# A change to a kernel

A Trainium2 kernel in Tile. Each change is traced through the code before it is run; then its result is given, and at the end why.

## The inputs

From the reference program:

~~~python
kernel_name = 'mk_adj_preln_d2_adj_512_bb5bd6'
~~~

The reference program's inputs, by name, type and shape:

~~~text
x: float32 [64, 256, 512]
adj: float32 [64, 256, 256]
L0_gnn_Wq_w: float32 [512, 512]
L0_gnn_Wq_b: float32 [512]
L0_gnn_Wk_w: float32 [512, 512]
L0_gnn_Wk_b: float32 [512]
L0_gnn_Wv_w: float32 [512, 512]
L0_gnn_Wv_b: float32 [512]
L1_gnn_W: float32 [512, 512]
L1_gnn_b: float32 [512]
~~~

## The kernel

This version passes the check below.

~~~python
from contextlib import ExitStack
import concourse.bass as bass
import concourse.tile as tile
from concourse import mybir
from concourse.bass import ts
from concourse.masks import make_identity
from concourse._compat import with_exitstack
F32 = mybir.dt.float32
AF = mybir.ActivationFunctionType
ALU = mybir.AluOpType
AX = mybir.AxisListType
@with_exitstack
def kernel_body(
    ctx: ExitStack,
    tc: tile.TileContext,
    x: bass.AP,
    adj: bass.AP,
    wq: bass.AP,
    bq: bass.AP,
    wk: bass.AP,
    bk: bass.AP,
    wv: bass.AP,
    bv: bass.AP,
    w1: bass.AP,
    b1: bass.AP,
    out: bass.AP,
):
    nc = tc.nc
    P = 128
    B, N, D = x.shape
    G = 2
    NP = B // G
    NB = N // P
    Q = 32
    NQ = P // Q
    TB = G * NB
    NT = G * N
    DC = D // P
    HD = D // 2
    EPS = 1e-5
    A11, A12, A22, S1, S2, S3, S4 = range(7)
    const = ctx.enter_context(tc.tile_pool(name="const", bufs=1))
    xp = ctx.enter_context(tc.tile_pool(name="xp", bufs=2))
    hp = ctx.enter_context(tc.tile_pool(name="hp", bufs=3))
    ap = ctx.enter_context(tc.tile_pool(name="ap", bufs=2))
    p1 = ctx.enter_context(tc.tile_pool(name="p1", bufs=1))
    p2 = ctx.enter_context(tc.tile_pool(name="p2", bufs=2))
    sm = ctx.enter_context(tc.tile_pool(name="sm", bufs=4))
    dr = ctx.enter_context(tc.tile_pool(name="dr", bufs=2, space=bass.MemoryType.DRAM))
    ps_m = ctx.enter_context(tc.tile_pool(name="ps_m", bufs=6, space=bass.MemoryType.PSUM))
    ps_k = ctx.enter_context(tc.tile_pool(name="ps_k", bufs=1, space=bass.MemoryType.PSUM))
    x_tiles, a_tiles, q_tiles = {}, {}, {}
    sub, add, mult = ALU.subtract, ALU.add, ALU.mult
    def of_graph(tile_, g):
        return tile_.rearrange("p (nb g) k -> p g nb k", g=G)[:, g]
    def in_dram(t, p, g):
        return t[G * p + g].rearrange("(nb p) k -> p nb k", p=P)
    def load_x(p):
        x_tiles[p] = xp.tile([P, TB, D], F32, tag="x", name=f"x_{p}")
        for g in range(G):
            nc.sync.dma_start(of_graph(x_tiles[p], g), in_dram(x, p, g))
    feats = {}
    def load_features(p):
        feats[p] = hp.tile([P, TB, D], F32, tag="h", name=f"h_a{p}")
        for g in range(G):
            nc.sync.dma_start(of_graph(feats[p], g), in_dram(x, p, g))
    def load_a(p):
        a_tiles[p] = ap.tile([P, TB, N], F32, tag="a", name=f"a_{p}")
        for g in range(G):
            nc.sync.dma_start(of_graph(a_tiles[p], g), in_dram(adj, p, g))
    def load_blocks(p):
        q_tiles[p] = p1.tile([P, NB, G * N // Q, Q], F32, tag="aq", name=f"aq_{p}")
        blocks = adj[G * p : G * p + G].rearrange(
            "g (j c) (kt i r) -> i c kt (g j) r", c=Q, i=NQ, r=Q
        )
        for i in range(NQ):
            nc.sync.dma_start(q_tiles[p][i * Q : (i + 1) * Q], blocks[i])
    wk_rows = p1.tile([P, DC, D], F32, tag="gT", name="wk_rows")
    wq_w1 = p1.tile([P, 7, 2, HD], F32, tag="yS", name="wq_w1")
    wq_rows = wq_w1[:, 0:DC].rearrange("p c h d -> p c (h d)")
    w1_21 = wq_w1[:, DC]
    wv_rows = p2.tile([P, DC, D], F32, tag="hT", name="wv_rows")
    w1_set = const.tile([P, 7, 2, HD], F32, tag="w1", name="w1_set")
    b_qk = const.tile([P, 2, DC], F32, tag="b_qk", name="b_qk")
    bqT, bkT = b_qk[:, 0], b_qk[:, 1]
    b1_all = const.tile([P, D], F32, tag="b1", name="b1_all")
    nc.gpsimd.dma_start(bqT, bq.rearrange("(c p) -> p c", p=P))
    nc.gpsimd.dma_start(bkT, bk.rearrange("(c p) -> p c", p=P))
    for half in range(2):
        cols = slice(half * HD, (half + 1) * HD)
        nc.sync.dma_start(
            wk_rows[:, :, cols], wk[:, cols].rearrange("(c p) d -> p c d", p=P)
        )
        nc.scalar.dma_start(
            wq_rows[:, :, cols], wq[:, cols].rearrange("(c p) d -> p c d", p=P)
        )
    load_features(0)
    load_a(0)
    nc.sync.dma_start(wv_rows, wv.rearrange("(c p) d -> p c d", p=P))
    load_features(1)
    load_a(1)
    def load_the_rest():
        load_features(2)
        spread_degrees(0)
        load_blocks(0)
        load_x(0)
        load_x(1)
        w1_view = w1.rearrange("(j t p) (i f) -> i j p t f", p=P, t=2, f=HD)
        nc.sync.dma_start(w1_set[:, A11], w1_view[0, 0])
        nc.sync.dma_start(w1_set[:, A12], w1_view[0, 1])
        nc.sync.dma_start(w1_21, w1_view[1, 0])
        nc.sync.dma_start(w1_set[:, A22], w1_view[1, 1])
        nc.sync.dma_start(b1_all, b1.partition_broadcast(P))
    ident = const.tile([P, P], F32, tag="ident", name="ident")
    make_identity(nc, ident)
    ones_sq = const.tile([P, P], F32, tag="ones_sq", name="ones_sq")
    nc.gpsimd.memset(ones_sq, 1.0)
    minus_half = const.tile([P, TB], F32, tag="mhalf", name="minus_half")
    nc.gpsimd.memset(minus_half, -0.5)
    m_set = const.tile([P, 7, 2, HD], F32, tag="m", name="m_set")
    v_set = const.tile([P, 7, 2, HD], F32, tag="wv", name="v_set")
    gb = const.tile([P, DC], F32, tag="gb", name="gb")
    c_all = ps_k.tile([P, D], F32, tag="c", name="c_all")
    b1_row = ps_k.tile([P, D], F32, tag="b1_row", name="b1_row")
    s0 = const.tile([P, 1], F32, tag="s0", name="s0")
    def weight_sums(w, w21, eng=nc.vector):
        eng.tensor_tensor(w[:, S1], w21, w[:, A22], add)
        eng.tensor_tensor(w[:, S2], w[:, S1], w[:, A11], sub)
        eng.tensor_tensor(w[:, S3], w[:, A11], w21, sub)
        eng.tensor_tensor(w[:, S4], w[:, A12], w[:, S2], sub)
    def half_of(w, w21, i, j):
        return w21 if (i, j) == (1, 0) else w[:, (A11, A12, None, A22)[2 * i + j]]
    def run_in():
        pm = ps_m.tile([P, P], F32, tag="pm", name="pm_run_in")
        for _ in range(7):
            nc.tensor.matmul(pm, ones_sq, ones_sq, start=True, stop=True)
    def merge_query_key():
        m21 = p1.tile([P, 2, HD], F32, tag="A1", name="m21")
        for half, dcs in ((0, (0, 1)), (1, (0, 1)), (0, (2, 3)), (1, (2, 3))):
            for dc in dcs:
                pm = ps_m.tile([P, HD], F32, tag="pm", name=f"pm_mT_{dc}_{half}")
                for oc in range(DC):
                    nc.tensor.matmul(
                        pm,
                        wq_rows[:, oc, ts(dc, P)],
                        wk_rows[:, oc, ts(half, HD)],
                        start=oc == 0,
                        stop=oc == DC - 1,
                    )
                copy = nc.scalar.copy if dc < 2 else nc.vector.tensor_copy
                copy(half_of(m_set, m21, half, dc // 2)[:, dc % 2, :], pm)
        weight_sums(m_set, m21)
    def weighted_rows(w, b, tag):
        acc = p1.tile([P, D], F32, tag=tag, name=f"wr_{tag}")
        nc.vector.tensor_scalar(acc, w[:, 0, :], b[:, 0:1], None, mult)
        for oc in range(1, DC):
            last = nc.vector.scalar_tensor_tensor(
                acc, w[:, oc, :], b[:, oc : oc + 1], acc, mult, add
            )
        return acc, last.ins
    def bias_products():
        bb = const.tile([P, DC], F32, tag="bb", name="bb")
        nc.vector.tensor_tensor(bb, bqT, bkT, mult)
        bs = const.tile([P, 1], F32, tag="bs", name="bs")
        nc.vector.tensor_reduce(bs, bb, AX.X, add)
        g_rows, last = weighted_rows(wk_rows, bqT, "A0")
        return bs, g_rows, last
    def bias_terms(bs, g_rows):
        pc = ps_m.tile([P, DC + 1], F32, tag="pm", name="pc_gb")
        for dc in range(DC):
            nc.tensor.matmul(
                pc[:, dc : dc + 1], g_rows[:, ts(dc, P)], ones_sq[:, 0:1], start=True, stop=True
            )
        nc.tensor.matmul(pc[:, DC : DC + 1], ones_sq, bs, start=True, stop=True)
        nc.vector.tensor_copy(gb, pc[:, 0:DC])
        nc.vector.tensor_copy(s0, pc[:, DC : DC + 1])
    def query_row(c_rows):
        nc.tensor.matmul(c_all, ones_sq, c_rows, start=True, stop=True)
    def transpose_value_weight():
        v21 = p1.tile([P, 2, HD], F32, tag="U3", name="v21")
        for dc in range(DC):
            pt = ps_m.tile([P, DC, P], F32, tag="pm", name=f"pt_wv_{dc}")
            for oc in range(DC):
                nc.tensor.transpose(pt[:, oc, :], wv_rows[:, oc, ts(dc, P)], ident)
            flat = pt.rearrange("p c o -> p (c o)")
            for half in range(2):
                nc.scalar.copy(
                    half_of(v_set, v21, half, dc // 2)[:, dc % 2, :], flat[:, ts(half, HD)]
                )
        return v21
    norms, deg, ds, terms, blocks, hTs, parts, second, sides = ({} for _ in range(9))
    flats, gTs, query_parts, weights, row_sums, turned, wTs, weight_parts, value_parts, aTs = (
        {} for _ in range(10)
    )
    node_parts = {}
    measured, offsets = [], []
    def inverse_root(src, plus, name, tag="ir_r"):
        s = sm.tile([P, TB], F32, tag="ir_s", name=f"irs_{name}")
        nc.gpsimd.tensor_scalar(s, src, plus, None, add)
        r = sm.tile([P, TB], F32, tag=tag, name=f"irr_{name}")
        nc.gpsimd.tensor_tensor(r, s, minus_half, ALU.pow)
        return r
    def scale_offset(xt, name, order, scale=None):
        mv = sm.tile([P, TB, 2], F32, tag="mv", name=f"mv_{name}")
        for t in order:
            st = sm.tile([P, 6], F32, tag="st", name=f"st_{name}_{t}")
            nc.vector.bn_stats(st, xt[:, t, :])
            last = nc.vector.bn_aggr(mv[:, t, :], st)
        measured.append(last.ins)
        rd = inverse_root(mv[:, :, 1], EPS, name)
        if scale is not None:
            rs = sm.tile([P, TB], F32, tag="rs", name=f"rs_{name}")
            nc.gpsimd.tensor_tensor(rs, rd, scale, mult)
            rd = rs
        nm = sm.tile([P, TB], F32, tag="nm", name=f"nm_{name}")
        nc.gpsimd.tensor_scalar(nm, mv[:, :, 0], -1.0, None, mult)
        nb = sm.tile([P, TB], F32, tag="nb", name=f"nb_{name}")
        offsets.append(nc.gpsimd.tensor_tensor(nb, nm, rd, mult).ins)
        return rd, nb
    def normed(h, xt, rd, nb):
        for t in range(TB):
            nc.scalar.activation(
                h[:, t, :],
                xt[:, t, :],
                AF.Relu,
                bias=nb[:, t : t + 1],
                scale=rd[:, t : t + 1],
            )
    def measure(p):
        norms[p] = scale_offset(feats[p], f"a{p}", range(TB))
    def norm_features(p):
        normed(feats[p], feats[p], *norms[p])
    def measure_again(p):
        norms[p] = scale_offset(x_tiles[p], f"b{p}", (2, 3, 0, 1), deg[p][0])
    def claim(p):
        second[p] = hp.tile([P, TB, D], F32, tag="h", name=f"h_b{p}")
    def second_norm(p):
        normed(second[p], x_tiles[p], *norms[p])
    def degrees(p):
        sums = sm.tile([P, TB], F32, tag="deg", name=f"deg_{p}")
        nc.vector.tensor_reduce(sums, a_tiles[p], AX.X, add)
        d = inverse_root(sums, 1.0, f"d{p}", "d")
        flats[p] = dr.tile([NT], F32, tag="drow", name=f"dflat_{p}")
        nc.sync.dma_start(flats[p].rearrange("(t p) -> p t", p=P), d)
        deg[p] = d, None
    def spread_degrees(p):
        row = p1.tile([P, NT], F32, tag="drow", name=f"drow_{p}")
        nc.sync.dma_start(row, flats[p].partition_broadcast(P))
        deg[p] = deg[p][0], row
    def weigh_degrees(p):
        a, (d, row) = a_tiles[p], deg[p]
        s = sm.tile([P, TB], F32, tag="s", name=f"s_{p}")
        scratch = p1.tile([P, N], F32, tag="ad", name=f"ad_{p}")
        row_of = row.rearrange("p (nb g q) -> p g nb q", g=G, q=P)
        for t in range(TB):
            nc.vector.scalar_tensor_tensor(
                scratch.rearrange("p (nb q) -> p nb q", q=P),
                a[:, t, :].rearrange("p (nb q) -> p nb q", q=P),
                1.0,
                row_of[:, t % G],
                mult,
                mult,
                accum_out=s[:, t : t + 1],
            )
        nc.vector.tensor_tensor(s, s, d, add)
        ds[p] = sm.tile([P, TB], F32, tag="ds", name=f"ds_{p}")
        nc.vector.tensor_tensor(ds[p], s, d, mult)
    def add_graph_bias(p):
        xt = x_tiles[p]
        for t in range(TB):
            nc.vector.scalar_tensor_tensor(
                xt[:, t, :], b1_row, ds[p][:, t : t + 1], xt[:, t, :], mult, add
            )
    def find_terms(p):
        acc = sm.tile([P, TB], F32, tag="ka", name=f"ka_{p}")
        scratch = p1.tile([P, D], F32, tag="gS", name=f"hc_{p}")
        for t in range(TB):
            nc.vector.scalar_tensor_tensor(
                scratch, feats[p][:, t, :], 1.0, c_all, mult, mult, accum_out=acc[:, t : t + 1]
            )
        terms[p] = sm.tile([P, TB], F32, tag="ks", name=f"ks_{p}")
        nc.vector.tensor_scalar(terms[p], acc, s0[:, 0:1], None, add)
    def turn_blocks(p):
        blocks[p] = p1.tile([P, TB, D], F32, tag="hq", name=f"hq_{p}")
        for t in range(TB):
            nc.vector.transpose(blocks[p][:, t, :], feats[p][:, t, :])
    def transpose_features(p):
        hTs[p] = p2.tile([P, DC, NT], F32, tag="hT", name=f"hT_{p}")
        for t in range(TB):
            pt = ps_m.tile([P, DC, P], F32, tag="pm", name=f"pt_h_{p}_{t}")
            for dc in range(DC):
                nc.tensor.transpose(pt[:, dc, :], feats[p][:, t, ts(dc, P)], ident)
            nc.scalar.copy(hTs[p][:, :, ts(t, P)], pt)
    def move(p, first, last):
        if first == 0:
            hTs[p] = p2.tile([P, DC, NT], F32, tag="hT", name=f"hT_{p}")
        src = blocks[p].rearrange("p t (dc j c) -> p j dc t c", j=NQ, c=Q)
        dst = hTs[p].rearrange("p dc (t i c) -> p i dc t c", i=NQ, c=Q)
        for n in range(first, last):
            i, j = n // NQ, n % NQ
            nc.scalar.copy(dst[j * Q : (j + 1) * Q, i], src[i * Q : (i + 1) * Q, j])
    def left_sums(eng, parts_, s, steps=(0, 1)):
        a11, a12, a21, a22 = parts_
        s1, s2, s4 = (s[:, i] for i in range(3))
        if 0 in steps:
            eng.tensor_tensor(s1, a21, a22, add)
            last = eng.tensor_tensor(s2, s1, a11, sub)
        if 1 in steps:
            eng.tensor_tensor(a21, a11, a21, sub)
            last = eng.tensor_tensor(s4, a12, s2, sub)
        if eng is nc.gpsimd:
            read(last)
        return a11, a12, a22, s1, s2, a21, s4
    def right_sums(eng, parts_, t):
        b11, b12, b21, b22 = parts_
        t1, t2, t4 = (t[:, i] for i in range(3))
        eng.tensor_tensor(t1, b12, b11, sub)
        eng.tensor_tensor(t2, b22, t1, sub)
        eng.tensor_tensor(b12, b22, b12, sub)
        last = eng.tensor_tensor(t4, b21, t2, sub)
        if eng is nc.gpsimd:
            read(last)
        return b11, b21, b22, t1, t2, b12, t4
    def halves(tile_):
        return [tile_[:, 2 * i : 2 * i + 2, ts(n, N)] for i in range(2) for n in range(2)]
    def find_feature_sums(p):
        hS = p1.tile([P, 3, 2, N], F32, tag="hS", name=f"hS_{p}")
        parts[p] = right_sums(nc.vector if p < 2 else nc.gpsimd, halves(hTs[p]), hS)
    def find_query_sums(p):
        gS = p1.tile([P, 3, 2, N], F32, tag="gS", name=f"gS_{p}")
        a11, a21, a12, a22 = halves(gTs[p])
        query_parts[p] = left_sums(nc.vector, (a11, a12, a21, a22), gS)
    def scale_weights(p, eng=None):
        rs = sm.tile([P, TB], F32, tag="rsum", name=f"rsum_{p}")
        nc.vector.reciprocal(rs, row_sums[p])
        for t in range(TB):
            row = weights[p][:, t // G, t % G]
            if eng:
                eng.tensor_scalar(row, row, rs[:, t : t + 1], None, mult)
            else:
                nc.scalar.mul(row, row, rs[:, t : t + 1])
    def turn_weights(p):
        turned[p] = p1.tile([P, NB, G, NB, P], F32, tag="gS", name=f"eq_{p}")
        for qb in range(NB):
            nc.vector.transpose(
                turned[p][:, qb].rearrange("p g kb k -> p (g kb k)"),
                weights[p][:, qb].rearrange("p g kb k -> p (g kb k)"),
            )
    def move_weights(p, first, last, eng=None):
        if first == 0:
            wTs[p] = p1.tile([P, NB, G, NB, P], F32, tag="wT", name=f"wT_{p}")
        src = turned[p].rearrange("p qb g kb (j c) -> p j (qb g kb) c", c=Q)
        dst = wTs[p].rearrange("p qb g kb (i c) -> p i (qb g kb) c", c=Q)
        for n in range(first, last):
            i, j = n // NQ, n % NQ
            copy = eng.tensor_copy if eng else nc.scalar.copy
            copy(dst[j * Q : (j + 1) * Q, i], src[i * Q : (i + 1) * Q, j])
    def find_weight_sums(p):
        wS = p1.tile([P, 3, G, P], F32, tag="wS", name=f"wS_{p}")
        quarters = [wTs[p][:, qb, :, kb, :] for qb in range(NB) for kb in range(NB)]
        weight_parts[p] = left_sums(nc.gpsimd, quarters, wS)
    def find_value_sums(p):
        b11, b21, b22, t1, t2, t3, t4 = value_parts[p]
        nc.gpsimd.tensor_tensor(t2, b22, t1, sub)
        read(nc.gpsimd.tensor_tensor(t4, b21, t2, sub))
    last_sums = []
    def turn_adjacency(p):
        if p < NP - 1:
            aTs[p] = p1.tile([P, NB, G, N], F32, tag="aT", name=f"aT_{p}")
        else:
            place = p2.tile([P, DC, NT], F32, tag="hT", name=f"aT_{p}")
            aTs[p] = place[:, 0:NB].rearrange("p nb (g q) -> p nb g q", g=G)
            last_sums.append(place[:, NB:DC].rearrange("p c (t g k) -> p (c t) g k", g=G, k=P))
        for kt in range(NB):
            nc.vector.transpose(
                aTs[p][:, kt].rearrange("p g q -> p (g q)"),
                q_tiles[p][:, kt].rearrange("p j r -> p (j r)"),
            )
        if p + 1 < NP:
            load_blocks(p + 1)
    def find_adjacency_sums(p):
        aT = aTs[p]
        for kt in (1, 0):
            diag = aT[:, kt, :, ts(kt, P)]
            nc.gpsimd.tensor_tensor(
                diag, diag, ident.unsqueeze(1).broadcast_to([P, G, P]), add
            )
        if p < NP - 1:
            aS = p1.tile([P, 3, G, P], F32, tag="aS", name=f"aS_{p}")
        else:
            aS = last_sums[0]
        quarters = [aT[:, j, :, ts(i, P)] for j in range(2) for i in range(2)]
        sides[p] = right_sums(nc.gpsimd, quarters, aS)
    node_sums = {}
    def find_node_sums(p, steps=(0, 1)):
        h = second[p]
        if 0 in steps:
            node_sums[p] = p1.tile([P, 3, G, HD], F32, tag="hbS", name=f"hbS_{p}")
        quarters = [h[:, j * G : j * G + G, ts(i, HD)] for i in range(2) for j in range(2)]
        eng = nc.gpsimd if p < NP - 2 else nc.vector
        node_parts[p] = left_sums(eng, quarters, node_sums[p], steps)
    def add_value_bias(p):
        nc.gpsimd.dma_start(
            x_tiles[p],
            bv.partition_broadcast(P).unsqueeze(1).broadcast_to([P, TB, D]),
            accum_op=add,
        )
    v = const.tile([P, TB, D], F32, tag="v", name="v")
    last_product = [None]
    last_read = {}
    def in_order(*args, **kwargs):
        with tc.issue_after(last_product[0]) if last_product[0] else ExitStack():
            last_product[0] = nc.tensor.matmul(*args, **kwargs).ins
    def read(ins):
        last_read[ins.ins.engine] = ins.ins
        return ins
    def temp(tag, name):
        return p1.tile([P, 2, HD], F32, tag=tag, name=f"{tag}_{name}")
    def products(name, shape, left_of, right_of, inner):
        banks = {}
        def product(bank, left, right, start=False):
            if start:
                banks[bank] = ps_m.tile(shape, F32, tag="pm", name=f"pm_{name}_{bank}")
            for r in range(2):
                for k in range(inner):
                    in_order(
                        banks[bank][:, r],
                        left_of(left, r, k),
                        right_of(right, r, k),
                        start=start and r == 0 and k == 0,
                        stop=r == 1 and k == inner - 1,
                        skip_group_check=True,
                    )
            return banks[bank]
        return product
    def query_stage(p):
        b11, b21, b22, t1, t2, t3, t4 = parts[p]
        gT = p1.tile([P, DC, NT], F32, tag="gT", name=f"gT_{p}")
        gTs[p] = gT
        product = products(
            f"g_{p}",
            [P, 2, HD],
            lambda w, r, k: m_set[:, w, k, ts(r, P)],
            lambda part, r, k: part[:, k, :],
            2,
        )
        a, u2, u3 = (temp(tag, f"g{p}") for tag in ("A1", "U2", "U3"))
        pm = {}
        def bias(i, r):
            return gb[:, 2 * i + r : 2 * i + r + 1]
        def block(i, n):
            return gT[:, 2 * i : 2 * i + 2, ts(n, N)]
        def corner(i, n, bank, more):
            for r in range(2):
                read(
                    nc.vector.scalar_tensor_tensor(
                        block(i, n)[:, r, :], bank[:, r, :], bias(i, r), more[:, r, :], add, add
                    )
                )
        def p_1():
            pm["chain"] = product(0, A11, b11, True)
            read(nc.scalar.copy(a, pm["chain"]))
        def p_5():
            pm["rest"] = product(2, S1, t1, True)
        def p_6():
            product(0, S2, t2)
            read(nc.scalar.copy(u2, pm["chain"]))
        def p_2():
            corner(0, 0, product(1, A12, b21, True), a)
        def p_7():
            product(0, S3, t3)
            read(nc.scalar.copy(u3, pm["chain"]))
            corner(1, 1, pm["rest"], u3)
        def p_4():
            product(0, A22, t4)
            for r in range(2):
                read(
                    nc.scalar.activation(
                        block(1, 0)[:, r, :], pm["chain"][:, r, :], AF.Identity, bias=bias(1, r)
                    )
                )
        def p_3():
            product(2, S4, b22)
            corner(0, 1, pm["rest"], u2)
        return {1: p_1, 2: p_2, 3: p_3, 4: p_4, 5: p_5, 6: p_6, 7: p_7}
    def value_stage(p):
        b11, b21, b22, t1, t2, t3, t4 = parts[p]
        product = products(
            f"v_{p}",
            [P, 2, HD],
            lambda part, r, k: part[:, k, ts(r, P)],
            lambda w, r, k: v_set[:, w, k, :],
            2,
        )
        pm, t = {}, {}
        vS = p1.tile([P, 3, G, HD], F32, tag="vS", name=f"vS_{p}")
        def block(i, n):
            return v[:, 2 * n : 2 * n + 2, ts(i, HD)]
        value_parts[p] = (
            *(block(0, 0), block(0, 1), block(1, 1)), *(vS[:, 0], vS[:, 1], block(1, 0), vS[:, 2])
        )
        def p_1():
            pm["chain"] = product(0, b11, A11, True)
            t["a"] = temp("A0", f"v{p}")
            read(nc.scalar.copy(t["a"], pm["chain"]))
        def p_5():
            pm["rest"] = product(2, t1, S1, True)
        def p_6():
            product(0, t2, S2)
            t["u2"] = temp("U2", f"v{p}")
            read(nc.scalar.copy(t["u2"], pm["chain"]))
        def p_2():
            side = product(1, b21, A12, True)
            read(nc.vector.tensor_tensor(block(0, 0), side, t["a"], add))
        def p_7():
            product(0, t3, S3)
            u3 = temp("A1", f"v{p}")
            read(nc.scalar.copy(u3, pm["chain"]))
            read(nc.vector.tensor_tensor(block(1, 1), pm["rest"], u3, add))
        def p_4():
            product(0, t4, A22)
            read(nc.vector.tensor_tensor(vS[:, 0], pm["chain"], block(0, 0), sub))
            read(nc.vector.tensor_tensor(block(1, 0), block(1, 1), pm["chain"], sub))
        def p_3():
            product(2, b22, S4)
            read(nc.vector.tensor_tensor(block(0, 1), pm["rest"], t["u2"], add))
        return {1: p_1, 2: p_2, 3: p_3, 4: p_4, 5: p_5, 6: p_6, 7: p_7}
    def score_stage(p):
        a11, a12, a22, s1, s2, s3, s4 = query_parts[p]
        b11, b21, b22, t1, t2, t3, t4 = parts[p]
        e = p1.tile([P, NB, G, NB, P], F32, tag="e", name=f"e_{p}")
        sums = sm.tile([P, TB], F32, tag="esum", name=f"esum_{p}")
        weights[p], row_sums[p] = e, sums
        product = products(
            f"s_{p}",
            [P, G, P],
            lambda part, g, k: part[:, k, ts(g, P)],
            lambda part, g, k: part[:, k, ts(g, P)],
            2,
        )
        pm = {}
        def block(qb, kb):
            return e[:, qb, :, kb, :]
        first, u2, u3, c22 = block(0, 0), block(0, 1), block(1, 0), block(1, 1)
        def exponentials(qb, kb, scores):
            for g in range(G):
                t = qb * G + g
                read(
                    nc.scalar.activation(
                        block(qb, kb)[:, g], scores[:, g], AF.Exp, bias=terms[p][:, t : t + 1]
                    )
                )
        def mask(qb):
            for g in range(G):
                t = qb * G + g
                row = e[:, qb, g].rearrange("p kb k -> p (kb k)")
                read(
                    nc.vector.scalar_tensor_tensor(
                        row, row, 1.0, a_tiles[p][:, t, :], mult, mult, accum_out=sums[:, t : t + 1]
                    )
                )
        def p_1():
            pm[0] = product(0, a11, b11, True)
            read(nc.scalar.copy(first, pm[0]))
        def p_6():
            pm[1] = product(1, s2, t2, True)
            read(nc.vector.tensor_tensor(u2, pm[1], first, add))
        def p_5():
            pm[2] = product(2, s1, t1, True)
        def p_7():
            product(1, s3, t3)
            read(nc.vector.tensor_tensor(u3, pm[1], first, add))
            read(nc.vector.tensor_tensor(c22, pm[2], u3, add))
        def p_2():
            product(0, a12, b21)
            exponentials(0, 0, pm[0])
            exponentials(1, 1, c22)
        def p_4():
            pm[3] = product(3, a22, t4, True)
            read(nc.vector.tensor_tensor(u3, pm[3], u3, add))
            exponentials(1, 0, u3)
        def p_3():
            product(2, s4, b22)
            read(nc.vector.tensor_tensor(u2, pm[2], u2, add))
            exponentials(0, 1, u2)
            mask(1)
            mask(0)
        return {1: p_1, 2: p_2, 3: p_3, 4: p_4, 5: p_5, 6: p_6, 7: p_7}
    def output_stage(p):
        a11, a12, a22, s1, s2, s3, s4 = weight_parts[p]
        b11, b21, b22, t1, t2, t3, t4 = value_parts[p]
        xt = x_tiles[p]
        product = products(
            f"o_{p}",
            [P, G, HD],
            lambda part, g, k: part[:, g, :],
            lambda part, g, k: part[:, g, :],
            1,
        )
        pm = {}
        def block(n, i):
            return xt[:, n * G : n * G + G, ts(i, HD)]
        def into(n, i, bank):
            read(nc.vector.tensor_tensor(block(n, i), bank, block(n, i), add))
        def by_way_of(tag, n, i):
            more = temp(tag, f"o{p}")
            read(nc.scalar.copy(more, pm["chain"]))
            eng = nc.gpsimd if p < NP - 1 else nc.vector
            read(eng.tensor_tensor(block(n, i), block(n, i), more, add))
        def p_1():
            pm["chain"] = product(0, a11, b11, True)
            by_way_of("A0", 0, 0)
        def p_5():
            pm["rest"] = product(2, s1, t1, True)
            into(1, 1, pm["rest"])
        def p_6():
            product(0, s2, t2)
            by_way_of("A1", 0, 1)
        def p_2():
            into(0, 0, product(1, a12, b21, True))
        def p_7():
            product(0, s3, t3)
            by_way_of("U3" if p < NP - 1 else "U2", 1, 1)
        def p_4():
            product(0, a22, t4)
            into(1, 0, pm["chain"])
        def p_3():
            product(2, s4, b22)
            into(0, 1, pm["rest"])
        return {1: p_1, 2: p_2, 3: p_3, 4: p_4, 5: p_5, 6: p_6, 7: p_7}
    def neighbour_stages(p):
        xt, d = x_tiles[p], deg[p][0]
        a11, a12, a22, s1, s2, s3, s4 = node_parts[p]
        c11, c21, c22, u1, u2, u3, u4 = sides[p]
        yS = p1.tile([P, 7, 2, N], F32, tag="yS", name=f"yS_{p}")
        b11, b21, b22, t1, t2, t3, t4 = (yS[:, i] for i in range(7))
        pm, t = {}, {}
        l_banks = {}
        def gather(bank, left, right, start=False):
            if start:
                l_banks[bank] = ps_m.tile([P, 2, G, P], F32, tag="pm", name=f"pm_l_{p}_{bank}")
            for fi in range(2):
                for g in range(G):
                    in_order(
                        l_banks[bank][:, fi, g, :],
                        left[:, g, ts(fi, P)],
                        right[:, g, :],
                        start=start and fi == 0 and g == 0,
                        stop=fi == 1 and g == 1,
                        skip_group_check=True,
                    )
            return l_banks[bank].rearrange("p f g i -> p f (g i)")
        product = products(
            f"w_{p}",
            [P, 2, HD],
            lambda part, r, k: part[:, k, ts(r, P)],
            lambda w, r, k: w1_set[:, w, k, :],
            2,
        )
        def block(i, n):
            return xt[:, n * G : n * G + G, ts(i, HD)]
        def factor(n, r):
            return d[:, n * G + r : n * G + r + 1]
        def into(i, n, bank):
            for r in range(G):
                to = block(i, n)[:, r, :]
                read(
                    nc.vector.scalar_tensor_tensor(
                        to, bank[:, r, :], factor(n, r), to, mult, add
                    )
                )
        def by_way_of(tag, i, n, behind=None):
            more = temp(tag, f"w{p}")
            for r in range(G):
                read(nc.scalar.mul(more[:, r, :], pm["w"][:, r, :], factor(n, r)))
            with tc.issue_after(behind) if behind else ExitStack():
                read(nc.gpsimd.tensor_tensor(block(i, n), block(i, n), more, add))
        def l_1():
            pm["l"] = gather(0, a11, c11, True)
            read(nc.scalar.copy(b11, pm["l"]))
        def l_2():
            side = gather(1, a12, c21, True)
            read(nc.vector.tensor_tensor(b11, side, b11, add))
        def l_6():
            gather(0, s2, u2)
            t["part"] = temp("U3", f"l{p}")
            read(nc.vector.tensor_tensor(t["part"], pm["l"], b11, sub))
        def l_5():
            pm["rest"] = gather(2, s1, u1, True)
        def l_7():
            gather(0, s3, u3)
            three = temp("A0", f"l{p}")
            read(nc.scalar.copy(three, pm["l"]))
            read(nc.vector.tensor_tensor(b22, pm["rest"], three, add))
            read(nc.gpsimd.tensor_tensor(t2, b22, t["part"], sub))
        def l_4():
            gather(0, a22, u4)
            read(nc.scalar.copy(b21, pm["l"]))
        def l_3():
            gather(2, s4, c22)
            read(nc.vector.tensor_tensor(t2, t2, pm["rest"], sub))
            read(nc.vector.tensor_tensor(t1, pm["rest"], t["part"], add))
            read(nc.gpsimd.tensor_tensor(t3, t2, b11, sub))
            read(nc.gpsimd.tensor_tensor(t4, b21, t2, sub))
        def w_1():
            pm["w"] = product(0, b11, A11, True)
            by_way_of("A1", 0, 0)
        def w_2():
            into(0, 0, product(1, b21, A12, True))
        def w_6():
            product(0, t2, S2)
            by_way_of("U2", 0, 1, offsets[-1] if p == NP - 2 else None)
        def w_5():
            pm["w_rest"] = product(2, t1, S1, True)
            into(1, 1, pm["w_rest"])
            if p == NP - 1:
                into(0, 1, pm["w_rest"])
        def w_7():
            product(0, t3, S3)
            by_way_of("U3", 1, 1)
        def w_3():
            if p < NP - 1:
                product(2, b22, S4)
                into(0, 1, pm["w_rest"])
                return
            for r in range(G):
                bank = ps_m.tile([P, HD], F32, tag="pm", name=f"pm_w_{p}_{3 + r}")
                for k in range(2):
                    in_order(
                        bank, b22[:, k, ts(r, P)], w1_set[:, S4, k, :], start=k == 0, stop=k == 1
                    )
                to = block(0, 1)[:, r, :]
                read(nc.vector.scalar_tensor_tensor(to, bank, factor(1, r), to, mult, add))
        def w_4():
            product(0, t4, A22)
            into(1, 0, pm["w"])
        return (
            {1: l_1, 2: l_2, 3: l_3, 4: l_4, 5: l_5, 6: l_6, 7: l_7},
            {1: w_1, 2: w_2, 3: w_3, 4: w_4, 5: w_5, 6: w_6, 7: w_7},
        )
    def store(p):
        xt = x_tiles[p]
        if p < NP - 1:
            for g in range(G):
                nc.sync.dma_start(in_dram(out, p, g), of_graph(xt, g))
            return
        for i, n in ((0, 0), (1, 1), (1, 0), (0, 1)):
            for g in range(G):
                (nc.sync, nc.scalar)[g].dma_start(
                    out[G * p + g, n * P : (n + 1) * P, ts(i, HD)], xt[:, n * G + g, ts(i, HD)]
                )
    def run(order, stages, work=None):
        begun = {}
        for token in order.split():
            letter, number = token[0], int(token[1])
            if letter not in begun:
                made = stages[letter]()
                if letter in "lwLW":
                    pair = "lw" if letter in "lw" else "LW"
                    begun[pair[0]], begun[pair[1]] = made
                else:
                    begun[letter] = made
            begun[letter][number]()
            todo = [c for c in (work or {}).get(token, ()) if c[1] < NP]
            if todo:
                with ExitStack() as behind:
                    for ins in last_read.values():
                        behind.enter_context(tc.issue_after(ins))
                    for call, p, *more in todo:
                        call(p, *more)
    def later(stage, p):
        return lambda: stage(p)
    def around(p):
        neighbours = later(neighbour_stages, p)
        return {
            "g": later(query_stage, p + 1),
            "o": later(output_stage, p),
            "v": later(value_stage, p + 1),
            "s": later(score_stage, p + 1),
            "l": neighbours,
            "w": neighbours,
        }
    def work_around(p):
        work = {
            "g1": [(move_weights, p, 8, 16)],
            "g6": [(find_weight_sums, p), (move, p + 2, 0, 4), (claim, p), (load_features, p + 3)],
            "g7": [(move, p + 2, 4, 6)],
            "o5": [(weigh_degrees, p + 1)],
            "o6": [(move, p + 2, 6, 10), (find_terms, p + 2)],
            "o7": [(move, p + 2, 10, 12), (degrees, p + 2), (add_value_bias, p + 1)],
            "v1": [(move, p + 2, 12, 16)],
            "o3": [(find_adjacency_sums, p), (measure_again, p)],
            "v5": [(find_query_sums, p + 1)],
            "v7": [(second_norm, p), (find_node_sums, p)],
            "v3": [(find_value_sums, p + 1)],
            "s3": [(spread_degrees, p + 2), (load_a, p + 3)],
            "l7": [(measure, p + 3)],
            "l4": [(scale_weights, p + 1)],
            "l3": [(find_feature_sums, p + 2)],
            "w2": [(turn_weights, p + 1)],
            "w6": [(norm_features, p + 3)],
            "w5": [(turn_adjacency, p + 1)],
            "w7": [(move_weights, p + 1, 0, 8)],
            "w3": [(turn_blocks, p + 3)],
            "w4": [(add_graph_bias, p), (store, p), (load_x, p + 2)],
        }
        if p == 0:
            work["g6"] = [(find_weight_sums, 0), (claim, 0), (load_features, 3)]
            work["g7"] = []
            work["o5"] = []
            work["o6"] = [(norm_features, 2), (find_terms, 1), (turn_blocks, 2)]
            work["o7"] = [
                (move, 2, 0, 2),
                (degrees, 2),
                (add_value_bias, 1),
            ]
            work["v1"] = [(move, 2, 2, 7)]
            work["v6"] = [(move, 2, 7, 11)]
            work["v7"] = [(move, 2, 11, 16)] + work["v7"]
            work["v3"] += [(lambda p: weight_sums(w1_set, w1_21, nc.gpsimd), 0)]
            work["l6"] = [(weigh_degrees, 1), (spread_degrees, 2), (load_a, 3)]
            work["s3"] = []
        if p == 1:
            work["g2"] = [(find_terms, 2)]
        return work
    run_in()
    bs, g_rows, last = bias_products()
    with tc.issue_after(last):
        measure(0)
        with tc.issue_after(measured[-1]):
            degrees(0)
        measure(1)
        load_the_rest()
        c_rows, last = weighted_rows(wq_rows, bkT, "U2")
    with tc.issue_after(last):
        merge_query_key()
    bias_terms(bs, g_rows)
    norm_features(0)
    transpose_features(0)
    v21 = transpose_value_weight()
    query_row(c_rows)
    find_feature_sums(0)
    run(
        "g1 g5 g6 g2 g7 v1 g4 g3 v5 v6 s1 s6 s5 s7 s2 s4 s3 v7 v2 v4 v3",
        {
            "g": later(query_stage, 0),
            "v": later(value_stage, 0),
            "s": later(score_stage, 0),
        },
        {
            "g1": [(lambda p: weight_sums(v_set, v21), 0)],
            "g6": [(norm_features, 1)],
            "g2": [(degrees, 1)],
            "g7": [(turn_blocks, 1), (find_terms, 0)],
            "g4": [(move, 1, 0, 6)],
            "g3": [(find_query_sums, 0)],
            "v6": [(move, 1, 6, 7)],
            "s1": [(move, 1, 7, 12)],
            "s3": [(scale_weights, 0, nc.vector), (turn_weights, 0), (load_a, 2)],
            "v7": [(move, 1, 12, 16), (find_feature_sums, 1), (add_value_bias, 0)],
            "v2": [(move_weights, 0, 0, 8)],
            "v3": [
                (turn_adjacency, 0),
                (weigh_degrees, 0),
                (spread_degrees, 1),
                (measure, 2),
                (find_value_sums, 0),
                (lambda p: nc.scalar.copy(b1_row, b1_all), 0),
            ],
        },
    )
    for p in range(NP - 2):
        run(
            "g1 g5 g6 g2 g7 o1 o5 g4 o6 g3 o2 o7 v1 o4 o3 v5 v6 v2 v7 s1 s6 v4 s5 v3 s7 "
            "l1 s2 l2 s4 l6 s3 l5 l7 w1 l4 l3 w2 w6 w5 w7 w3 w4",
            around(p),
            work_around(p),
        )
    p = NP - 2
    ends = later(neighbour_stages, NP - 1)
    run(
        "g1 g5 g6 g2 g7 o1 o5 g4 o6 g3 o2 o7 v1 o4 o3 v5 v6 s1 s6 s5 s7 s2 s4 s3 v7 v2 v4 v3 "
        "l1 l2 l6 l5 l7 O1 l4 O5 l3 O6 O2 O7 O3 O4 w1 w2 w6 w5 w7 w3 L1 L2 "
        "w4 L6 L5 L7 W1 L4 L3 W2 W6 W5 W7 W4 W3",
        {**around(p), "O": later(output_stage, NP - 1), "L": ends, "W": ends},
        {
            "g1": [(move_weights, p, 8, 16)],
            "g6": [(find_weight_sums, p)],
            "o5": [(weigh_degrees, p + 1), (turn_adjacency, p + 1)],
            "o7": [(add_value_bias, p + 1)],
            "o3": [(find_adjacency_sums, p), (find_query_sums, p + 1)],
            "s1": [(find_adjacency_sums, p + 1)],
            "s6": [(measure_again, p)],
            "s3": [(scale_weights, p + 1, nc.vector), (turn_weights, p + 1)],
            "v7": [
                (claim, p),
                (second_norm, p),
                (find_node_sums, p, (0,)),
                (move_weights, p + 1, 0, 8, nc.gpsimd),
            ],
            "l2": [(find_node_sums, p, (1,))],
            "v3": [(move_weights, p + 1, 8, 12)],
            "l1": [
                (move_weights, p + 1, 12, 16),
                (find_weight_sums, p + 1),
                (find_value_sums, p + 1),
            ],
            "O4": [(measure_again, p + 1)],
            "w7": [(claim, p + 1), (second_norm, p + 1), (find_node_sums, p + 1, (0,))],
            "w4": [(find_node_sums, p + 1, (1,))],
            "L7": [(add_graph_bias, p), (store, p)],
            "L3": [(add_graph_bias, p + 1)],
            "W3": [(store, p + 1)],
        },
    )
_INS = [
    "x",
    "adj",
    "L0_gnn_Wq_w",
    "L0_gnn_Wq_b",
    "L0_gnn_Wk_w",
    "L0_gnn_Wk_b",
    "L0_gnn_Wv_w",
    "L0_gnn_Wv_b",
    "L1_gnn_W",
    "L1_gnn_b",
]
_OUTS = [((64, 256, 512), "float32")]
def kernel(**inputs):
    import numpy as _np
    import concourse.bacc as _bacc
    import concourse.tile as _tile
    from concourse import mybir as _mybir
    from concourse.bass_utils import run_bass_kernel_spmd as _run
    nc = _bacc.Bacc("TRN2", target_bir_lowering=False, num_devices=1)
    arrays, args = {}, []
    for name in _INS:
        a = _np.ascontiguousarray(inputs[name])
        arrays[f"in_{name}_dram"] = a
        args.append(nc.dram_tensor(f"in_{name}_dram", a.shape, _mybir.dt.from_np(a.dtype), kind="ExternalInput").ap())
    for i, (shape, dtype) in enumerate(_OUTS):
        dt = _mybir.dt.from_np(_np.dtype(dtype))
        args.append(nc.dram_tensor(f"out_{i}_dram", shape, dt, kind="ExternalOutput").ap())
    with _tile.TileContext(nc) as tc:
        kernel_body(tc, *args)
    r = _run(nc, [arrays], core_ids=[0])
    got = tuple(r.results[0][f"out_{i}_dram"] for i in range(len(_OUTS)))
    return got[0]
~~~

## The check

Each version is built for the chip and then run in the instruction-level simulator with its race detector on. The run must end, and the outputs must be finite and agree with the reference within bounds. A version can fail by a data race, a semaphore race, a deadlock, NaN or inf, wrong values, a read of memory that it has not written, or a refusal by the build. The simulator fills memory that was never written with NaN and refuses most reads of bytes that still belong to an earlier tile. Tile gives a tile its slot at its first write; tiles of one tag take their slots in the order in which the code first writes them, while other ready work may be reordered; a deadlock over slots is found when the kernel is built. The race detector takes semaphore waits and drains, with what follows from them, as order. Queue order serves between TensorE's matmuls and transposes, except in the row-tile case below; on another engine it does not order a compute instruction's write after an earlier compute instruction's read, whatever the distance. It also counts as data races, when nothing orders them, two engines on one PSUM bank and 32-partition quadrant, reads included; two matmuls from different row tiles of one tiling mode into one bank and quadrant; and two Pool instructions in which different Q7 cores both read or both write the same 16 partitions, the cores being counted from each operand's start partition. A wait on an engine's compute instruction covers its earlier compute instructions. Most reads of SBUF or PSUM bytes last written under another tensor's name are refused, padding included.

## Change 1, to the kernel above

~~~diff
--- before.py
+++ after.py
@@ -299,14 +299,15 @@
         for n in range(first, last):
             i, j = n // NQ, n % NQ
             nc.scalar.copy(dst[j * Q : (j + 1) * Q, i], src[i * Q : (i + 1) * Q, j])
-    def left_sums(eng, parts_, s, steps=(0, 1)):
+    def left_sums(eng, parts_, s, steps=(0, 1, 2)):
         a11, a12, a21, a22 = parts_
         s1, s2, s4 = (s[:, i] for i in range(3))
         if 0 in steps:
             eng.tensor_tensor(s1, a21, a22, add)
             last = eng.tensor_tensor(s2, s1, a11, sub)
         if 1 in steps:
-            eng.tensor_tensor(a21, a11, a21, sub)
+            (nc.gpsimd if len(steps) == 1 else eng).tensor_tensor(a21, a11, a21, sub)
+        if 2 in steps:
             last = eng.tensor_tensor(s4, a12, s2, sub)
         if eng is nc.gpsimd:
             read(last)
@@ -392,7 +393,7 @@
         quarters = [aT[:, j, :, ts(i, P)] for j in range(2) for i in range(2)]
         sides[p] = right_sums(nc.gpsimd, quarters, aS)
     node_sums = {}
-    def find_node_sums(p, steps=(0, 1)):
+    def find_node_sums(p, steps=(0, 1, 2)):
         h = second[p]
         if 0 in steps:
             node_sums[p] = p1.tile([P, 3, G, HD], F32, tag="hbS", name=f"hbS_{p}")
@@ -632,8 +633,15 @@
         xt, d = x_tiles[p], deg[p][0]
         a11, a12, a22, s1, s2, s3, s4 = node_parts[p]
         c11, c21, c22, u1, u2, u3, u4 = sides[p]
-        yS = p1.tile([P, 7, 2, N], F32, tag="yS", name=f"yS_{p}")
-        b11, b21, b22, t1, t2, t3, t4 = (yS[:, i] for i in range(7))
+        if p < NP - 1:
+            yS = p1.tile([P, 7, 2, N], F32, tag="yS", name=f"yS_{p}")
+            b11, b21, b22, t1, t2, t3, t4 = (yS[:, i] for i in range(7))
+        else:
+            yA = p1.tile([P, 4, 2, N], F32, tag="gT", name=f"yA_{p}")
+            yB = p1.tile([P, 3, 2, N], F32, tag="hq", name=f"yB_{p}")
+            b11, b21, b22, t1, t2, t3, t4 = [yA[:, i] for i in range(4)] + [
+                yB[:, i] for i in range(3)
+            ]
         pm, t = {}, {}
         l_banks = {}
         def gather(bank, left, right, start=False):
@@ -881,7 +889,7 @@
     run(
         "g1 g5 g6 g2 g7 o1 o5 g4 o6 g3 o2 o7 v1 o4 o3 v5 v6 s1 s6 s5 s7 s2 s4 s3 v7 v2 v4 v3 "
         "l1 l2 l6 l5 l7 O1 l4 O5 l3 O6 O2 O7 O3 O4 w1 w2 w6 w5 w7 w3 L1 L2 "
-        "w4 L6 L5 L7 W1 L4 L3 W2 W6 W5 W7 W4 W3",
+        "L6 L5 L7 W1 L4 L3 w4 W6 W5 W7 W2 W4 W3",
         {**around(p), "O": later(output_stage, NP - 1), "L": ends, "W": ends},
         {
             "g1": [(move_weights, p, 8, 16)],
@@ -897,8 +905,9 @@
                 (second_norm, p),
                 (find_node_sums, p, (0,)),
                 (move_weights, p + 1, 0, 8, nc.gpsimd),
+                (find_node_sums, p, (1,)),
             ],
-            "l2": [(find_node_sums, p, (1,))],
+            "l6": [(find_node_sums, p, (2,))],
             "v3": [(move_weights, p + 1, 8, 12)],
             "l1": [
                 (move_weights, p + 1, 12, 16),
@@ -906,10 +915,16 @@
                 (find_value_sums, p + 1),
             ],
             "O4": [(measure_again, p + 1)],
-            "w7": [(claim, p + 1), (second_norm, p + 1), (find_node_sums, p + 1, (0,))],
-            "w4": [(find_node_sums, p + 1, (1,))],
-            "L7": [(add_graph_bias, p), (store, p)],
-            "L3": [(add_graph_bias, p + 1)],
+            "w6": [
+                (claim, p + 1),
+                (second_norm, p + 1),
+                (find_node_sums, p + 1, (0,)),
+                (find_node_sums, p + 1, (1,)),
+            ],
+            "L6": [(find_node_sums, p + 1, (2,))],
+            "L4": [(add_graph_bias, p)],
+            "w4": [(store, p)],
+            "W6": [(add_graph_bias, p + 1)],
             "W3": [(store, p + 1)],
         },
     )
~~~

### Trace

1. The hunks, in order.
 - `left_sums`: the steps become (0, 1, 2). The in-place `a21` subtraction goes to `nc.gpsimd` when `len(steps) == 1`, and `s4` becomes step 2.
 - `find_node_sums`: the default steps follow.
 - `neighbour_stages`: for p = 31 (NP = 32) the 7-part tile of tag `yS` is replaced by `yA` (tag `gT`) and `yB` (tag `hq`).
 - Last `run` order: `w4` moves after `L3`; `W2` moves after `W7`.
 - Work table: node sums are split over `v7`/`l6` and `w6`/`L6`, `add_graph_bias(30)` goes to `L4`, `store(30)` to `w4`, and `add_graph_bias(31)` to `W6`.

2. Python names in `left_sums`. With steps (1,), nothing binds `last`. Is it used? Only under `if eng is nc.gpsimd: read(last)`. `eng = nc.gpsimd if p < NP - 2 else nc.vector` gives vector for p = 30 and 31, the only split calls. Every other caller has the default three steps, whose length is 3, so its engine and order are as before. `find_node_sums(p, (1,))` reads `node_sums[p]`, bound by the (0,) call just before it. No exception.

3. Values of the split sums. Step 0 reads the old `a21` for `s1 = a21 + a22` on Vector, then Pool writes `a21 = a11 - a21`. The write follows the read in trace order, so Tile's WAR tracking makes Pool wait on Vector. Operands are SBUF fp32 on 128 partitions, legal for Pool, and the output equals one input exactly. Consumers: `l1` reads a11, `l2` a12, `l6` s2, `l5` s1, `l7` s3 (the overwritten a21), `l4` a22, `l3` s4. Step 1 is traced at `v7`, before `l7`. Step 2 is traced after `l6`, before `l3`. For p = 31, steps 0 and 1 are traced at `w6` and step 2 at `L6`, before `L7` and `L3`. Every part is written before its read.

4. `hbS` has one slot. hbS_31 is first written at `w6`; hbS_30 is last read by the `l3` gather, which precedes `O6` and all `w` tokens. Tag `h` has three slots: at `w6` h_b30 may still be held and h_b31 wants one, while h_a31 was finished by `find_terms` and the turned blocks in an earlier round. Both fit.

5. New home for the products. `gT` tiles are [P, 4, 512] fp32, 8 KiB per partition; `yA` [P, 4, 2, 256] is also 8 KiB. `hq` is 8 KiB and `yB` is 6 KiB. No tag grows. gT_31 is read by `find_query_sums(31)` and the `s` products, all before `v7`. hq_31 is read by `move(31, ...)` in the round of p = 29. First writes are `L1`'s copy into b11 (yA) and `L7`'s t2 (yB). The slots are free and each slice is written under its new name before `W` reads it: b11 at L1/L2, t2 at L7/L3, t1, t3, t4 at L3, b21 at L4, b22 at L7.

6. Could keeping `w4` late hang on SBUF? yS_30 now lives until `w4`, which follows `L3`. With the old tile this would block L1's copy, but yA and yB belong to other tags. `w4` takes no temp. U3 is freed by w7's Pool add, taken by L6, last read in L3, then taken by W7. A1 passes from w1 to W1, U2 from w6 to W6, A0 from O1 to L7. No holder waits for a later user.

7. PSUM slots. From w1 the tiles are w0, w1, w2, L0, L1, L2, W0. W0 is the seventh with w0 still open: would six slots rotating strictly deadlock? In the first run of the passing code the tiles are g0, g2, g1, v0, v2, s0, s1, s2, s3, v1. v1 is six after v0, and v0 stays open until `v4`, after `v2`. Strict rotation would hang there, so slots come from whichever are free. At `W1` the live tiles are w0, L0, L2 and W0, at most four besides draining readers. After w4, W0, W2, W1 and two W3 banks make five. All fit in six.

8. Accumulation chains. The `w` chain remains 1, 6, 7, 4; `L` remains 1, 6, 7, 4; `W` runs 1, 6, 7, 4. `W2` uses bank 1 alone. w0 keeps its own bank, so L and W `start` clears do not reach its bits: the Trainium skill's PSUM page limits a clear to one 2 KiB bank and the quadrants written. Each copy out of a chain precedes the next product in trace order and is waited on.

9. Output order. `add_graph_bias(30)` at L4 adds to xt before w4's `into(1, 0)`; these sums commute. `run` calls the stage before its work, so `store(30)` at `w4` follows that last `into`. `add_graph_bias(31)` at W6 follows `second_norm(31)`, traced at `w6`, and precedes `store(31)` at W3. The norm therefore still sees x without the graph bias, as before.

10. Pool neighbours. `v7` now puts the 128-partition subtraction next to the eight 32-partition `move_weights(31, 0, 8, nc.gpsimd)` copies. Counted from the operand start, core 0 writes partitions 32-47 in a copy with j = 1, while core 2 writes them in the subtraction. The bytes differ (wT_31 against h_b30), and the subtraction's data waits name Scalar and Vector, not the copies. Is this an unordered pair? The same shape stands in the passing code: adjacency sums of p = 31 and the `measure_again(30)` Pool operations cover 128 partitions, precede the copies, and share no data with them; the copies wait on Vector's transposes, which need none of those Pool results. Either Tile orders such pairs or disjoint bytes are not counted. This is evidence, not a printed wait, so some risk stays.

11. Scheduling cycles. Work is issued behind `last_read`, always earlier instructions. The Pool subtraction at `w6` needs `second_norm(31)`, which needs norms from `O4` and x from the O stage. Neither needs w7 or later. w6's `offsets[-1]` is still the one made at `O4`. No cycle appears.

12. Weighing. Slots, chains, write-before-read and store order close on printed lines. The riskiest new access is the Pool write of a21 in h_b30 after the Pool copies; its byte hazards close through Vector's read in step 0, while its core pairing rests on step 10. A pass is the forecast, with a data race as the main alternative.

Verdict before the run: it passes the check (chance of passing: 77 in 100).

### Result

The version passed the check. It also gave the right result on a Trainium2 chip.

## Why change 1 passed

A near version deadlocked:

~~~text
DeadlockException: Deadlock detected!
Tile yS_31_14463 (needed by I-14469, InstTensorCopy from kernel.py::681) is waiting for a slot of tag 'yS' of pool 'p1' (bufs=1); all of that tag's slots are held by yS_30_14299.
If the tiles on a line above must be live at the same time, raise bufs= for their tag or give some of them another tag.
  line 952, in kernel: with _tile.TileContext(nc) as tc:
~~~

From that version to this one:

~~~diff
--- before.py
+++ after.py
@@ -634,6 +634,13 @@
         a11, a12, a22, s1, s2, s3, s4 = node_parts[p]
         c11, c21, c22, u1, u2, u3, u4 = sides[p]
-        yS = p1.tile([P, 7, 2, N], F32, tag="yS", name=f"yS_{p}")
-        b11, b21, b22, t1, t2, t3, t4 = (yS[:, i] for i in range(7))
+        if p < NP - 1:
+            yS = p1.tile([P, 7, 2, N], F32, tag="yS", name=f"yS_{p}")
+            b11, b21, b22, t1, t2, t3, t4 = (yS[:, i] for i in range(7))
+        else:
+            yA = p1.tile([P, 4, 2, N], F32, tag="gT", name=f"yA_{p}")
+            yB = p1.tile([P, 3, 2, N], F32, tag="hq", name=f"yB_{p}")
+            b11, b21, b22, t1, t2, t3, t4 = [yA[:, i] for i in range(4)] + [
+                yB[:, i] for i in range(3)
+            ]
         pm, t = {}, {}
         l_banks = {}
~~~

The place most easily broken is the start of `L1`. The order string runs `L1 L2 L6 L5 L7 W1 L4 L3 w4`, and `w4` calls `product(0, t4, A22)`, whose `t4` is the last part of `yS_30`. Tag `yS` is in `p1` with `bufs=1`, so `yS_30` keeps its only slot until that late product.

In the near version round 31 also took a `yS` tile. The message says `yS_31` is needed by an InstTensorCopy while all slots are held by `yS_30`; the copy is likely `nc.scalar.copy(b11, pm["l"])` in `l_1`. The cycle follows from the code. `in_order` places w4's matmuls behind the L gathers. `gather(0, s2, u2)` of `L6` adds into the bank that this copy must read first. The copy waits for the slot, and the slot waits for w4.

The `else` branch puts round 31 in `tag="gT"` and `tag="hq"`. `gT_31` is last read by `find_query_sums` and the score products, which end at `s3`; `hq_31` is last read by `move` in the round before. Both slots are free by `L1`, at 8 and 6 KiB inside 8 KiB slots.

The rule, from the message and the check: a tile gets its slot at first write, and a one-slot tag cannot serve two tiles whose uses overlap.

The trace in hindsight. Step 6 decided it: it said the old tile "would block L1's copy", which is what the near version's message reports, and step 5 showed the two new slots free. 

The pass settles step 10's doubt for this build: the Pool subtraction beside the `move_weights` copies raised no race. It does not show which of step 10's two explanations holds. The run on the chip gave the right result, which is one observation and no proof of order between those Pool instructions. Step 10 rested partly on a guess from the passing code. Step 7's reading of free PSUM slots also fits the successful build.

To carry over. When a product that reads a one-slot tile is moved behind the next round's first write of the same tag, check that in-order matmuls do not close a cycle, and that any borrowed tag's last reader comes earlier.
